# A change to a kernel

A Trainium2 kernel in raw Bass. Each change is traced through the code before it is run; then its result is given, and at the end why.

## The inputs

From the reference program:

~~~python
kernel_name = 'mk_recurrent_d1_jaxref_r4_34a3f0'
~~~

The reference program's inputs, by name, type and shape:

~~~text
L0_attn_x: float32 [4, 2048, 256]
L0_attn_Wq: float32 [256, 256]
L0_attn_bq: float32 [256]
L0_attn_Wk: float32 [256, 256]
L0_attn_bk: float32 [256]
L0_attn_Wv: float32 [256, 256]
L0_attn_bv: float32 [256]
L0_attn_gamma: float32 [1]
L0_ffn_w_gate: float32 [704, 256]
L0_ffn_w_up: float32 [704, 256]
L0_ffn_w_down: float32 [256, 704]
~~~

## The kernel

This version passes the check below. Parts that the changes do not touch are left out, as marked.

~~~python
from contextlib import ExitStack
import concourse.bass as bass
from concourse import mybir
from concourse.alu_op_type import AluOpType as ALU
ACT = mybir.ActivationFunctionType
AX = mybir.AxisListType
F32 = mybir.dt.float32
F16 = mybir.dt.float16
BF16 = mybir.dt.bfloat16
P = 128
D = 256
I = 704
BATCHES = 4
TOKENS = 2048
ROWS = BATCHES * TOKENS
PAIRS = ROWS // (2 * P)
PB = TOKENS // (2 * P)
BLK = 16
XB = D // BLK
HB = I // BLK
CH = I // 2
CB = CH // BLK
KD = D // P
NCH = 2 * I // P
LOCH = NCH // 2
GUR = 2 * I // P
R0 = (GUR + 1) // 2
RING = 12
TRING = 14
GRING = 10
ENDS = PB - 2
LEADA, LEADB, LEADN, LEADT, LAGH, LAGE = 3, 2, 2, 1, 2, PB + 3
EPS_LN = 1e-5
EPS_SUM = 1e-6
TIE = 1.0 + 2.0 ** -22
BIG = 2.0 ** 22
CUT = 1.5 * BIG
XSCALE = 256.0
WTOP = 1024.0
HTOP = 256.0
MTOP = 1024.0
def build(nc, x, Wq, bq, Wk, bk, Wv, bv, gamma, w_gate, w_up, w_down, out):
    xf = x.rearrange("b c d -> (b c) d").rearrange("(u p j) d -> u p (j d)", p=P, j=2)
    of = out.rearrange("b c d -> (b c) d").rearrange("(u p j) d -> u p (j d)", p=P, j=2)
    with ExitStack() as ctx:
        def sb(name, shape, dt=F32):
            return ctx.enter_context(nc.sbuf_tensor(name, shape, dt))
        def ps(name, shape, dt=F32):
            return ctx.enter_context(nc.psum_tensor(name, shape, dt))
        def sem(name):
            return ctx.enter_context(nc.semaphore(name))
        GU = ps("GU", [P, 2, 2, 512])
        TR = ps("TR", [P, 2, 1024], F16)
        DS = ps("DS", [P, 512])
        G = ps("G", [P, 512])
# ... lines 56 to 68 left out
        bbc = sb("bbc", [P, 2, D])
# ... lines 70 to 123 left out
        t1q, t1k, prod = HLs, As, wqkv
# ... lines 125 to 128 left out
        raw = sb("raw", [P, KD, D])
# ... lines 130 to 155 left out
        DN = I + 64
# ... lines 157 to 166 left out
        S = {n: sem(n) for n in names}
        def wait(eng, name, value):
            if not (isinstance(value, int) and value <= 0):
                eng.wait_ge(S[name], value)
        def wait_apart(eng, name, value):
            eng.wait_ge(S["consts"], 1)
            wait(eng, name, value)
        def ring(t, u, n):
            if isinstance(u, int):
                return t[:, u % n]
            k = t[:, bass.ds(u % n, 1)]
            dims = "b c" if len(t.shape) == 4 else "b c d"
            return k.rearrange(f"p a {dims} -> p (a b) {dims[2:]}")
        def rows(t, u):
            if isinstance(u, int):
                return t[u]
            return t[bass.ds(u.with_bounds(min_val=0, max_val=PAIRS - 1), 1)].rearrange("o p n -> p (o n)")
        def in_order(ap):
            return ap.rearrange("p (n e k) -> p n e k", e=2, k=BLK)
        def paired(ap):
            return ap.rearrange("p (n k e) -> p n k e", k=BLK, e=2)
        def paired_in_order(ap):
            return ap.rearrange("p (n k e) -> p n e k", k=BLK, e=2)
        def per_block(ap):
            return ap.rearrange("p (n e) -> p n e", e=2)
        def spread(ap, blks):
            return ap.rearrange("p (n o e) -> p n o e", o=1, e=2).broadcast_to([P, blks // 2, BLK, 2])
        def spread_in_order(ap, blks):
            return ap.rearrange("p (n e o) -> p n e o", o=1, e=2).broadcast_to([P, blks // 2, 2, BLK])
        ASKS = {(-1, 1, 2): "gram0_first", (0, 0, 1): "gram0_last", (0, 1, 2): "gram1", (1, 1, 0): "turn",
                (2, 0, 0): "t1q", (2, 1, 0): "t1k", (3, 0, 0): "cols", (3, 0, 2): "norms", (3, 1, 2): "raw",
                (4, 0, 2): "tailor", (4, 1, 2): "product", (5, 1, 2): "high_low", (6, 0, 1): "row"}
        ANSWERS = {(0, 1, 0): "gram0", (1, 0, 0): "sums", (1, 0, 1): "gram1", (1, 1, 1): "turn", (2, 0, 2): "t1q",
                   (2, 1, 1): "t1k", (3, 0, 1): "cols", (3, 1, 1): "norms", (4, 0, 1): "raw", (4, 1, 0): "tailor",
                   (5, 0, 1): "product", (6, 0, 0): "high_low", (6, 0, 1): "row"}
        ASKS_END = {(-1, 1, 2): "gram0_first", (0, 0, 0): "gram0_last", (0, 1, 0): "gram1", (1, 0, 1): "turn",
                    (1, 1, 1): "t1q", (2, 0, 0): "t1k", (2, 0, 2): "cols", (2, 1, 1): "norms", (3, 0, 0): "raw",
                    (3, 0, 2): "tailor", (3, 1, 1): "product", (5, 1, 2): "high_low_row"}
        ANSWERS_END = {(0, 0, 2): "gram0", (0, 1, 2): "gram1", (1, 0, 0): "sums", (1, 1, 0): "turn", (1, 1, 2): "t1q",
                       (2, 0, 1): "t1k", (2, 1, 0): "cols", (2, 1, 2): "norms", (3, 0, 1): "raw", (3, 1, 0): "tailor",
                       (3, 1, 2): "product", (5, 1, 2): "high_low_row"}
        def at_step(table, table_end, b, at):
            return (table_end if isinstance(b, int) and b == BATCHES - 1 else table).get(at)
        def own_value(eng, value, low, high):
            r = eng.alloc_register()
            eng.reg_add(r, value, 0)
            return eng.snap(r, min_val=low, max_val=high)
        def drive(eng, iteration):
            for p in range(-LEADT, PB + 4):
                iteration(p, p % 2, 0, p - PB + 3)
            with eng.Fori(1, BATCHES - 1) as b:
                for i in range(4, PB + 4):
                    iteration(b * PB + i, i % 2, b, i - PB + 3)
            for p in range(3 * PB + 4, PAIRS + 1):
                iteration(p, p % 2, BATCHES - 1, p - 4 * PB + 3)
            for p in range(PAIRS + 1, PAIRS + LAGE + 1):
                iteration(p, p % 2, BATCHES - 1, p - 4 * PB + 3, tail=True, h_at=p if p == PAIRS + 1 else None)
        def active(p, tail, h_at):
            if tail:
                on = dict.fromkeys(("xf", "xa", "xb", "xn", "xt", "m", "mb"), False)
                return on | dict(h=h_at is not None, e=p - LAGE < PAIRS, o=True)
            if isinstance(p, int):
                has = lambda u: 0 <= u < PAIRS
                return dict(xf=has(p + LEADA + 1), xa=has(p + LEADA), xb=has(p + LEADB), xn=has(p + LEADN), xt=has(p + LEADT), m=has(p), mb=has(p - 1),
                            h=has(p - LAGH), e=has(p - LAGE), o=has(p - LAGE - 1))
            return dict.fromkeys(("xf", "xa", "xb", "xn", "xt", "m", "mb", "h", "e", "o"), True)
        def at_end(p):
            return isinstance(p, int) and p - LAGE - 1 >= PAIRS - ENDS
        def end_row(p):
            return xend[p - (LAGE + 1) - (PAIRS - ENDS)]
        def pending(p):
            before = active(p - 1, False, None)
            return before["e"] and before["m"]
        def s_bank(k, j, m_on):
            return DS[:, D:2 * D] if m_on else GU[:, j, k, 0:D]
        def w_units():
            out_ = []
            for r0, r1 in ((0, R0), (R0, GUR)):
                out_.append((wraw[:, r0 * D:r1 * D], [paired(gun[q][:, r0 * D:r1 * D]) for q in range(2)], (r1 - r0) * XB))
            off = [0, 64]
            both = [wn[:, 2 * GUR * D + 2 * q * DN:2 * GUR * D + 2 * (q + 1) * DN]
                    .rearrange("p (n i) -> p n i", n=2)[:, :, off[q]:off[q] + I] for q in range(2)]
            out_.append((draw, both, 4 * CB))
            return out_
        def gate_up_copies(r):
            wview = wgu[:, :, :, :, :].rearrange("p q k m n -> p (q k) m n")
            tv = GU[:, r % 2, 0, :].rearrange("p (c n) -> p c n", c=4)
            b0, b1 = 8 * r, 8 * r + 8
            while b0 < b1:
                e = min(b1, (b0 // CB + 1) * CB)
                yield (wview[:, :, b0 // CB, b0 % CB * BLK:(b0 % CB + e - b0) * BLK],
                       tv[:, :, (b0 - 8 * r) * BLK:(e - 8 * r) * BLK])
                b0 = e
        def down_slots(p, j):
            n = 2 * p + j if isinstance(p, int) else -1
            return list(enumerate(down_groups()))[2 * n:2 * n + 2] if 0 <= n < len(down_groups()) // 2 else []
        def down_groups():
            total = NCH + LOCH + 1
            return [(n, c0, min(8, total - c0)) for n in range(2) for c0 in range(0, total, 8)]
        def down_columns(n, c):
            if c < 6:
                return dn[0][n][:, c * P:(c + 1) * P]
            if c < NCH:
                return dn[0][n][:, c * P - I:(c + 1) * P - I]
            return dn[1][n][:, (c - NCH) * P:(c - NCH + 1) * P]
        block = ctx.enter_context(nc.Block())
        @block.sync
        def _(sp):
            wr = wraw.rearrange("p (r d) -> p r d", d=D)
            def load_x(u, k):
                wait(sp, "xs_done", u - 1)
                sp.dma_start(xin[:, k].rearrange("p j d -> p (j d)"), rows(xf, u)).then_inc(S[f"x_in{k}"], 16)
            load_x(0, 0)
            sp.dma_start(wr[:, 0:5, :], w_gate[0:640].rearrange("(r p) d -> p r d", p=P)).then_inc(S["w_in0"], 16)
            sp.dma_start(wr[0:64, 5, :], w_gate[640:704]).then_inc(S["w_in0"], 16)
            sp.dma_start(wr[64:128, 5, :], w_up[0:64]).then_inc(S["w_in0"], 16)
            sp.dma_start(wr[:, 6:11, :], w_up[64:704].rearrange("(r p) d -> p r d", p=P)).then_inc(S["w_in1"], 16)
            load_x(1, 1)
            sp.dma_start(draw.rearrange("p (n i) -> p n i", n=2),
                         w_down.rearrange("(n p) i -> p n i", p=P)).then_inc(S["w_in2"], 16)
            sp.dma_start(wqkv[:, 0], Wq.rearrange("(k p) d -> p k d", p=P)).then_inc(S["small_w"], 16)
            sp.dma_start(wqkv[:, 1], Wk.rearrange("(k p) d -> p k d", p=P)).then_inc(S["small_w"], 16)
            sp.dma_start(wvx[:, :, 0:D], Wv.rearrange("(k p) d -> p k d", p=P)).then_inc(S["small_w"], 16)
            sp.dma_start(brow[:, 0], bq.rearrange("(o d) -> o d", o=1)).then_inc(S["small_w"], 16)
            sp.dma_start(brow[:, 1], bk.rearrange("(o d) -> o d", o=1)).then_inc(S["small_w"], 16)
            sp.dma_start(bbc[:, 0], bq.rearrange("(o d) -> o d", o=1).broadcast_to([P, D])).then_inc(S["small_w"], 16)
            sp.dma_start(bbc[:, 1], bk.rearrange("(o d) -> o d", o=1).broadcast_to([P, D])).then_inc(S["small_w"], 16)
            sp.dma_start(gam[:, :], gamma.rearrange("(o d) -> o d", o=1).broadcast_to([P, 1])).then_inc(S["small_w"], 16)
            for k in range(KD):
                sp.dma_start(bcol[:, k:k + 1], bq[k * P:(k + 1) * P].rearrange("(p o) -> p o", o=1)).then_inc(S["small_w"], 16)
                sp.dma_start(bcol[:, 2 + k:3 + k], bk[k * P:(k + 1) * P].rearrange("(p o) -> p o", o=1)).then_inc(S["small_w"], 16)
                sp.dma_start(wvx[:, k, D:D + 1], bv[k * P:(k + 1) * P].rearrange("(p o) -> p o", o=1)).then_inc(S["small_w"], 16)
            load_x(2, 0)
            def iteration(p, k, b=0, i=-1, tail=False, h_at=None):
                on = active(p, tail, h_at)
                if on["xf"]:
                    load_x(p + LEADA + 1, (k + LEADA + 1) % 2)
                if isinstance(p, int) and p == PAIRS - 1:
                    for name, value in (("xs_done", PAIRS), ("xlo", PAIRS), ("xt_d", PAIRS), ("xg_d", PAIRS)):
                        sp.wait_ge(S[name], value)
                    for z in range(ENDS):
                        sp.dma_start(xend[z], rows(xf, PAIRS - ENDS + z)).then_inc(S["xend_in"], 16)
                if on["e"] and not (isinstance(p, int) and p - LAGE >= PAIRS - ENDS):
                    ke = (k + LAGE) % 2
                    sp.dma_start(xe[:, ke], rows(xf, p - LAGE)).then_inc(S[f"xe_in{ke}"], 16)
                if on["o"]:
                    e = p - LAGE - 1
                    wait(sp, "o_d", e + 1)
                    ko = (k + LAGE + 1) % 2
                    sp.dma_start(rows(of, e), end_row(p) if at_end(p) else o[:, ko]).then_inc(S[f"out_d{ko}"], 16)
            drive(sp, iteration)
            sp.wait_ge(S["out_d0"], 8 * PAIRS)
            sp.wait_ge(S["out_d1"], 8 * PAIRS)
        @block.gpsimd
        def _(pool):
            g = nc.gpsimd
            g.memset(id16[:, :], 0.0).then_inc(S["consts"], 1)
            g.memset(id32[:, :], 0.0).then_inc(S["consts"], 1)
            g.memset(half[:, :], -0.5).then_inc(S["consts"], 1)
            pool.wait_ge(S["consts"], 3)
            g.affine_select(out=id16[:, :], in_=id16[:, :], compare_op=ALU.not_equal, fill=1.0, base=0,
                            pattern=[[-1, P]], channel_multiplier=1).then_inc(S["consts"], 1)
            g.affine_select(out=id32[:, :], in_=id32[:, :], compare_op=ALU.not_equal, fill=1.0, base=0,
                            pattern=[[-1, P]], channel_multiplier=1).then_inc(S["consts"], 1)
            pool.wait_ge(S["ones"], 1)
            def w_divide(z):
                src, _, blks = w_units()[z]
                pool.wait_ge(S["wrrd"], z + 1)
                if z == 2:
                    pool.wait_ge(S["wgd"], 1)
                g.tensor_tensor(paired_in_order(w_t[z][:, 0:blks * BLK]), in_order(src),
                                spread_in_order(wrr[:, 96 * z:96 * z + blks], blks), ALU.mult).then_inc(S["wtd"], 1)
            def x_rstd(p):
                u = p + LEADA
                wait(pool, "var_e", u + 1)
                wait(pool, "xs_done", u)
                g.tensor_tensor(rs[:, :], ve[:, :], half[:, 0:2], ALU.pow).then_inc(S["rstd"], 1)
                wait(pool, "rstd", u + 1)
                wait(pool, "var_m", u + 1)
                g.tensor_tensor(x_shift[:, :], nm[:, :], rs[:, :], ALU.mult).then_inc(S["nb_d"], 1)
            def x_low(p, k):
                u, q = p + LEADA, (k + LEADA) % 2
                wait(pool, "xhi", u + 1)
                slot = ring(xnat, u, RING)
                g.tensor_tensor(slot[:, :, D:2 * D], xs[:, q], slot[:, :, 0:D], ALU.subtract).then_inc(S["xlo"], 1)
            def x_divide(p, k):
                u, q = p + LEADA, (k + LEADA) % 2
                wait(pool, "xrr_d", u + 1)
                wait(pool, "xg_d", u)
                g.tensor_tensor(paired_in_order(xt[:, :]), in_order(xs[:, q].rearrange("p j d -> p (j d)")),
                                spread_in_order(xrr[:, :], 2 * XB), ALU.mult).then_inc(S["xt_d"], 1)
# ... lines 358 to 360 left out
            w_divide(1)
            pool.wait_ge(S["wmaxd"], 2)
            g.partition_all_reduce(wall[:, :], wmax[:, :], P, bass.bass_isa.ReduceOp.max).then_inc(S["walld"], 1)
            x_divide(-3, 1)
            x_rstd(-2)
# ... lines 366 to 369 left out
            def norm_products(b):
                for z, (t1, wT) in enumerate(((t1q, wqT), (t1k, wkT))):
                    wait(pool, "t1_ev", 2 * b + 2)
                    g.tensor_tensor(prod[:, z], t1[:, :, :], wT[:, :, :], ALU.mult).then_inc(S["prod1"], 1)
                    wait(pool, "prod1", 2 * b + z + 1)
                    g.tensor_tensor(prod[:, z, 0], prod[:, z, 0], prod[:, z, 1], ALU.add).then_inc(S["prod_d"], 1)
            def iteration(p, k, b=0, i=-1, tail=False, h_at=None):
                on = active(p, tail, h_at)
                if i == 3:
                    wait(pool, "gram_d", 2 * b + 2)
                if on["mb"]:
                    u, q = p - 1, (k + 1) % 2
                    wait(pool, "hrr_d", u + 1)
                    wait(pool, "hg_d", u)
                    g.tensor_tensor(paired(ht[:, 0:2 * I]), paired(h[:, q]), spread(hrr[:, q], 4 * CB),
                                    ALU.mult).then_inc(S["ht_d"], 1)
                last_batch = isinstance(b, int) and b == BATCHES - 1
                if on["xa"]:
                    x_low(p, k)
                    x_divide(p, k)
                if on["o"]:
                    e, ko = p - LAGE - 1, (k + LAGE + 1) % 2
                    wait(pool, "y_d", 2 * e + 2)
                    if at_end(p):
                        pool.wait_ge(S["xend_in"], 16 * ENDS)
                        g.tensor_tensor(end_row(p), y[:, ko], end_row(p), ALU.add).then_inc(S["o_d"], 1)
                    else:
                        wait(pool, f"xe_in{ko}", 8 * (e - ko) + 16)
                        wait(pool, f"out_d{ko}", 8 * (e - ko))
                        g.tensor_tensor(o[:, ko], y[:, ko], xe[:, ko], ALU.add).then_inc(S["o_d"], 1)
                if on["xf"]:
                    x_rstd(p + 1)
                if i == 2:
                    norm_products(b)
                if i == (2 if last_batch else 3):
                    wait(pool, "nrm2", b + 1)
                    g.tensor_tensor(inv[:, :], nrm[:, :], half[:, :], ALU.pow).then_inc(S["inv_d"], 1)
                if i == (3 if last_batch else 5):
                    wait_apart(pool, "mtop_d", b + 1)
                    g.partition_all_reduce(mall[:, :], mtop[:, :], P, bass.bass_isa.ReduceOp.max).then_inc(S["mall_d"], 1)
            drive(pool, iteration)
        @block.scalar
        def _(act):
            a = nc.scalar
            def w_abs(z):
                _, _, blks = w_units()[z]
                act.wait_ge(S["wtd"], z + 1)
                if z == 2:
                    act.wait_ge(S["wgd"], 1)
                a.activation(w_T[z][:, 0:blks * BLK], w_t[z][:, 0:blks * BLK], ACT.Abs, scale=BIG).then_inc(S["wTd"], 1)
            def gate_up_out(r):
                act.wait_ge(S["w_tr"], r + 1)
                for dst, src in gate_up_copies(r):
                    last = a.copy(dst, src)
                last.then_inc(S["w_ev"], 1)
            def attention_weights_out():
                for i, dst in enumerate((wqT, wkT)):
                    act.wait_ge(S["a_tr"], i + 1)
                    a.copy(dst[:, :, :], G[:, :].rearrange("p (k n) -> p k n", k=KD)).then_inc(S["a_ev"], 1)
                act.wait_ge(S["wvs_mm"], 1)
                a.copy(wvs[:, :], G[:, 0:D + 2]).then_inc(S["wvs_ev"], 1)
            def silu(p, j, c):
                n = 4 * p + 2 * j + c
                wait(act, "gu_d", n + 1)
                wait(act, "h_d", n - 1)
                if isinstance(n, int) and n == 0:
                    act.wait_ge(S["wkapd"], 1)
                a.activation(sil[:, c], GU[:, c, 0, 0:CH], ACT.Silu, scale=wkap[:, 0:1]).then_inc(S["sil_d"], 1)
            def hidden_out(p, j):
                n = 2 * (p - LAGH) + j
                wait(act, "down_d", n - 1)
                wait(act, "hA_tr", n + 1)
                a.copy(hqT[:, j, 0:6], TR[:, j, 0:6 * P].rearrange("p (c m) -> p c m", m=P)).then_inc(S["hA_ev"], 1)
                wait(act, "hB_tr", n + 1)
                a.copy(hqT[:, j, 6:NCH], TR[:, 1 - j, 0:5 * P].rearrange("p (c m) -> p c m", m=P)).then_inc(S["hB_ev"], 1)
            def xn_out(u, at, j, done):
                rows_ = ring(xnT, u, TRING)[:, j].rearrange("p (z m) t -> p z m t", m=KD)
                from_ = TR[:, j, 512:1024].rearrange("p (z m t) -> p z m t", z=2, m=KD)
                for m in range(KD):
                    last = a.activation(rows_[:, :, m], from_[:, :, m], ACT.Copy, accum_out=xsum[:, m, at + j:at + j + 1])
                last.then_inc(S[done], 1)
            def rows_out(p, k, j, n_on, e_on, b, i):
                q = (k + LEADT) % 2
                wait(act, "x_tr", 2 * (p + LEADT) + j + 1)
                wait(act, "gu_d", 4 * (p + LEADT - 1))
                last = a.copy(xqT[:, q, j], TR[:, j, 0:512].rearrange("p (c m) -> p c m", m=P))
                if not n_on:
# ... lines 457 to 463 left out
            def g_out(p, k, j, e_on):
                u = p - LAGH
                wait(act, "down_d", 2 * u + j + 1)
                if e_on:
                    wait(act, "y_d", 2 * (p - LAGE))
                a.activation(ring(gring, u, GRING)[:, j], DS[:, 0:D], ACT.Silu,
                             scale=hun[:, (k - LAGH) % 2, j:j + 1]).then_inc(S["g_d"], 1)
            def x_abs(p, k):
                u = p + LEADB
                wait(act, "xt_d", u + 1)
                wait(act, "xg_d", u)
                a.activation(xT[:, :], xt[:, :], ACT.Abs, scale=BIG).then_inc(S["xT_d"], 1)
            def h_abs(p):
                wait(act, "ht_d", p)
                wait(act, "hg_d", p - 1)
                a.activation(hT[:, 0:2 * I], ht[:, 0:2 * I], ACT.Abs, scale=BIG).then_inc(S["hT_d"], 1)
# ... lines 480 to 504 left out
            def down_out(p, j):
                for i, (n, c0, nc_) in down_slots(p, j):
                    act.wait_ge(S["w_tr"], GUR + i + 1)
                    a.copy(wdT[:, c0:c0 + nc_, n * P:(n + 1) * P],
                           TR[:, (i + j) % 2, 0:nc_ * P].rearrange("p (c m) -> p c m", m=P)).then_inc(S["w_ev"], 1)
            def iteration(p, k, b=0, i=-1, tail=False, h_at=None):
                on = active(p, tail, h_at)
                h_p = p if h_at is None else h_at
                if i == 3:
                    wait(act, "gram_d", 2 * b + 2)
                if on["xa"]:
                    x_norm(p, k)
                if on["m"]:
                    silu(p, 0, 0)
                down_out(p, 0)
                if on["h"]:
                    hidden_out(h_p, 0)
                if on["xb"]:
                    x_abs(p, k)
                if on["m"]:
                    silu(p, 0, 1)
                if on["mb"]:
                    h_abs(p)
                if on["xt"]:
                    rows_out(p, k, 0, on["xn"], on["e"], b, i)
                if on["h"]:
                    g_out(h_p, k, 0, on["e"])
                if on["m"]:
                    silu(p, 1, 0)
                down_out(p, 1)
                if on["h"]:
                    hidden_out(h_p, 1)
                if on["m"]:
                    silu(p, 1, 1)
                if on["xt"]:
                    rows_out(p, k, 1, on["xn"], on["e"], b, i)
                if on["h"]:
                    g_out(h_p, k, 1, on["e"])
# ... lines 543 to 547 left out
        def _(dve):
# ... lines 549 to 560 left out
            def x_front(p, k):
                u, q = p + LEADA, (k + LEADA) % 2
                dve.wait_ge(S[f"x_in{q}"], 8 * (u - q) + 16)
                for j in range(2):
                    v.bn_stats(st[:, j], xin[:, q, j]).then_inc(S["stats"], 1)
            def x_var(p, part):
                u = p + LEADA
                if part == 0:
                    for j in range(2):
                        v.bn_aggr(mv[:, j], st[:, j]).then_inc(S["aggr"], 1)
                if part == 1:
                    wait(dve, "aggr", 2 * u + 2)
                    wait(dve, "nb_d", u)
                    v.tensor_scalar(nm[:, :], mv[:, :, 0], -1.0, None, ALU.mult).then_inc(S["var_m"], 1)
                    v.tensor_scalar(ve[:, :], mv[:, :, 1], EPS_LN, 1.0 / XSCALE ** 2, ALU.add, ALU.mult).then_inc(S["var_e"], 1)
            def x_scales(p, k, part):
                u, q = p + LEADA, (k + LEADA) % 2
                if part == 0:
                    wait(dve, "xs_done", u + 1)
                    v.tensor_reduce(xam[:, :], xs[:, q].rearrange("p j (b k) -> p (j b) k", b=XB), AX.X, ALU.max, apply_absolute_value=True).then_inc(S["xamax"], 1)
                if part == 1:
                    wait(dve, "xamax", u + 1)
                    v.tensor_scalar(xss[:, q], xam[:, :], TIE / 6.0, 1e-12 * XSCALE, ALU.mult, ALU.max).then_inc(S["xss_d"], 1)
                if part == 2:
                    wait(dve, "xss_d", u + 1)
                    wait(dve, "xt_d", u)
                    v.reciprocal(xrr[:, :], xss[:, q]).then_inc(S["xrr_d"], 1)
                    v.tensor_scalar(xs1[:, q], xss[:, q], -1.0, None, ALU.mult).then_inc(S["xs1_d"], 1)
                if part == 3:
                    wait(dve, "xs1_d", u + 1)
                    v.scalar_tensor_tensor(xs2[:, q], xss[:, q], -1.0, xs1[:, q], ALU.mult, ALU.subtract).then_inc(S["xs2_d"], 1)
            def x_round(p, k, part):
                u, q = p + LEADB, (k + LEADB) % 2
                if part == 0:
                    wait(dve, "xT_d", u + 1)
                    v.scalar_tensor_tensor(xt[:, :], xT[:, :], CUT, xt[:, :], ALU.max, ALU.add).then_inc(S["xw_d"], 1)
                if part == 1:
                    wait(dve, "xw_d", u + 1)
                    v.scalar_tensor_tensor(xg[:, :], xT[:, :], CUT, xt[:, :], ALU.max, ALU.subtract).then_inc(S["xg_d"], 1)
                if part == 2:
                    wait(dve, "xg_d", u + 1)
# ... lines 602 to 606 left out
            def h_mul(p, k, j, c):
                n = 4 * p + 2 * j + c
                wait(dve, "sil_d", n + 1)
                if j == 0 and c == 0:
                    wait(dve, "ht_d", p - 1)
                v.scalar_tensor_tensor(h[:, k, (2 * j + c) * CH:(2 * j + c + 1) * CH], GU[:, c, 1, 0:CH], wkap[:, 0:1],
                                       sil[:, c], ALU.mult, ALU.mult).then_inc(S["h_d"], 1)
            def h_scales(p, k, part):
                u, q = p, k
                if part == 0:
                    wait(dve, "h_d", 4 * u + 4)
                    v.tensor_reduce(per_block(ham[:, :]), paired_in_order(h[:, q]), AX.X, ALU.max,
                                    apply_absolute_value=True).then_inc(S["ham_d"], 1)
                if part == 1:
                    wait(dve, "ham_d", u + 1)
                    v.tensor_scalar(hss[:, :], ham[:, :], TIE / 6.0, 1e-12, ALU.mult, ALU.max).then_inc(S["hss_d"], 1)
                if part == 2:
                    wait(dve, "hss_d", u + 1)
                    v.reciprocal(hrr[:, q], hss[:, :]).then_inc(S["hrr_d"], 1)
            def h_parts(p, k, part):
                u, q = p - 1, (k + 1) % 2
                if part == 0:
                    v.tensor_reduce(hmx[:, :], hss[:, :].rearrange("p (j b) -> p j b", j=2), AX.X, ALU.max).then_inc(S["hmx_d"], 1)
                if part == 1:
                    wait(dve, "hmx_d", u + 1)
                    v.reciprocal(hbe[:, :], hmx[:, :]).then_inc(S["hbe_d"], 1)
                    wait(dve, "g_d", 2 * (u - 1))
                    v.tensor_scalar(hun[:, q], hmx[:, :], wkap[:, 1:2], None, ALU.mult).then_inc(S["hun_d"], 1)
                if part == 2:
                    wait(dve, "hbe_d", u + 1)
                    v.tensor_tensor(hsp[:, :].rearrange("p (j b) -> p j b", j=2), hss[:, :].rearrange("p (j b) -> p j b", j=2),
                                    hbe[:, :].rearrange("p (j o) -> p j o", o=1).broadcast_to([P, 2, HB]), ALU.mult).then_inc(S["hsp_d"], 1)
                if part == 3:
                    wait(dve, "hsp_d", u + 1)
                    v.tensor_scalar(hs1[:, q], hsp[:, :], -HTOP, None, ALU.mult).then_inc(S["hs1_d"], 1)
                if part == 4:
                    wait(dve, "hs1_d", u + 1)
                    v.scalar_tensor_tensor(hs2[:, q], hsp[:, :], -HTOP, hs1[:, q], ALU.mult, ALU.subtract).then_inc(S["hs2_d"], 1)
            def h_round(p, k, part):
                u, q = p - 1, (k + 1) % 2
                if part == 0:
                    wait(dve, "hT_d", u + 1)
                    v.scalar_tensor_tensor(ht[:, 0:2 * I], hT[:, 0:2 * I], CUT, ht[:, 0:2 * I], ALU.max, ALU.add).then_inc(S["hw_d"], 1)
                if part == 1:
                    wait(dve, "hw_d", u + 1)
                    v.scalar_tensor_tensor(hg[:, 0:2 * I], hT[:, 0:2 * I], CUT, ht[:, 0:2 * I], ALU.max, ALU.subtract).then_inc(S["hg_d"], 1)
                if part >= 2:
                    j = part - 2
# ... lines 655 to 660 left out
            def e_mul(p, k, j, m_on):
                e = p - LAGE
                n = 2 * e + j
                wait(dve, "s_d", n + 1)
                wait(dve, "g_d", n + 1)
                if j == 0:
                    wait(dve, "o_d", e - 1)
                v.scalar_tensor_tensor(y[:, (k + LAGE) % 2, j * D:(j + 1) * D], s_bank(k, j, m_on), unm[:, 0:1],
                                       ring(gring, e, GRING)[:, j], ALU.mult, ALU.mult).then_inc(S["y_d"], 1)
            def answer(b, step):
                down = 1.0 / XSCALE ** 2
                if step in ("gram0", "gram1"):
                    m = int(step == "gram1")
                    wait(dve, "gram_d", 2 * b + m + 1)
                    v.tensor_scalar(HLs[:, m], G[:, D:2 * D], down, None, ALU.mult).then_inc(S["gram_e1"], 1)
                    wait(dve, "gram_e1", 2 * b + m + 1)
                    if m:
# ... lines 678 to 680 left out
                if step == "sums":
                    wait(dve, "x_ev", 2 * ((b + 1) * PB - 1))
                    v.tensor_reduce(ssum[:, :], xsum[:, :, :], AX.X, ALU.add).then_inc(S["sum_rd"], 1)
                    wait(dve, "sum_rd", b + 1)
                    v.tensor_scalar(scol[:, :], ssum[:, :], 1.0 / XSCALE, None, ALU.mult).then_inc(S["sum_ev"], 1)
                if step == "turn":
                    wait(dve, "lh_tr", b + 1)
# ... lines 688 to 713 left out
                if step == "tailor":
# ... lines 715 to 722 left out
                    wait(dve, "den2", b + 1)
                    v.tensor_scalar(den[:, :], den[:, :], float(D), None, ALU.add).then_inc(S["den3"], 1)
                    wait(dve, "den3", b + 1)
                    v.reciprocal(den[:, :], den[:, :]).then_inc(S["den4"], 1)
                    wait(dve, "den4", b + 1)
                    v.tensor_scalar(gt[:, :], den[:, :], gam[:, 0:1], None, ALU.mult).then_inc(S["gt_d"], 1)
                    wait(dve, "gt_d", b + 1)
                    v.tensor_tensor(gi[:, :], gt[:, :], inv[:, 0:2], ALU.mult).then_inc(S["gi_d"], 1)
                    v.tensor_scalar(rt[:, :], gt[:, :], wvs[:, D:D + 1], None, ALU.mult).then_inc(S["rt_d"], 1)
                    for i in range(2):
                        v.scalar_tensor_tensor(mt[:, i, i * P:(i + 1) * P], wvs[:, i * P:(i + 1) * P], gt[:, i:i + 1], id32[:, :],
# ... lines 734 to 737 left out
                if step == "product":
# ... lines 739 to 747 left out
                    wait(dve, "mt_d", 4 * b + 4)
                    v.tensor_reduce(mtop[:, :], mt[:, :, :], AX.XY, ALU.max, apply_absolute_value=True).then_inc(S["mtop_d"], 1)
                if step in ("high_low", "high_low_row"):
                    wait(dve, "mall_d", b + 1)
                    v.tensor_scalar(unm[:, :], mall[:, :], 1.0 / (MTOP * XSCALE), None, ALU.mult).then_inc(S["kap1"], 1)
                    v.reciprocal(kap[:, :], mall[:, :]).then_inc(S["kap1"], 1)
                    wait(dve, "kap1", 2 * b + 2)
                    v.tensor_scalar(kap[:, :], kap[:, :], MTOP, None, ALU.mult).then_inc(S["kap_d"], 1)
                    wait(dve, "kap_d", b + 1)
                    wait(dve, "m_tr", b + 1)
                    gm = G[:, :].rearrange("p (k n) -> p k n", k=KD)
                    v.tensor_scalar(Mx[:, 0], gm, kap[:, 0:1], None, ALU.mult).then_inc(S["mhi_d"], 1)
                    wait(dve, "mhi_d", b + 1)
                    v.scalar_tensor_tensor(Mx[:, 1], gm, kap[:, 0:1], Mx[:, 0], ALU.mult, ALU.subtract).then_inc(S["mats"], 1)
                if step in ("row", "high_low_row"):
                    wait(dve, "r_tr", b + 1)
                    v.tensor_scalar(Rx[0:1, :], G[0:1, 0:D], kap[0:1, 0:1], None, ALU.mult).then_inc(S["rhi_d"], 1)
                    wait(dve, "rhi_d", b + 1)
                    v.scalar_tensor_tensor(Rx[32:33, :], G[0:1, 0:D], kap[0:1, 0:1], Rx[0:1, :], ALU.mult,
                                           ALU.subtract).then_inc(S["mats"], 1)
            def w_scales(z):
                src, _, blks = w_units()[z]
                own = slice(96 * z, 96 * z + blks)
                dve.wait_ge(S[f"w_in{z}"], 48 if z == 0 else 16)
                v.tensor_reduce(wam[:, own], src.rearrange("p (b k) -> p b k", k=BLK),
                                AX.X, ALU.max, apply_absolute_value=True).then_inc(S["wamax"], 1)
                dve.wait_ge(S["wamax"], z + 1)
                v.tensor_scalar(wss[:, own], wam[:, own], TIE / 6.0, 1e-12, ALU.mult, ALU.max).then_inc(S["wssd"], 1)
                dve.wait_ge(S["wssd"], z + 1)
                v.reciprocal(wrr[:, own], wss[:, own]).then_inc(S["wrrd"], 1)
            def w_largest():
                for m, own in enumerate((slice(0, GUR * XB), slice(192, 192 + 4 * CB))):
                    v.tensor_reduce(wmax[:, m:m + 1], wam[:, own], AX.X, ALU.max).then_inc(S["wmaxd"], 1)
            def w_parts():
                dve.wait_ge(S["walld"], 1)
                v.tensor_scalar(wbeta[:, :], wall[:, :], 6e-12, 1.0 / WTOP, ALU.max, ALU.mult).then_inc(S["wbet"], 1)
                dve.wait_ge(S["wbet"], 1)
                v.tensor_scalar(wkap[:, 0:1], wbeta[:, 0:1], 1.0 / (XSCALE * TIE * TIE), None, ALU.mult).then_inc(S["wkapd"], 1)
                v.tensor_scalar(wkap[:, 1:2], wbeta[:, 1:2], 1.0 / (HTOP * TIE * TIE), None, ALU.mult).then_inc(S["bpre"], 1)
                v.reciprocal(wall[:, :], wbeta[:, :]).then_inc(S["wbet"], 1)
                dve.wait_ge(S["wbet"], 2)
# ... lines 789 to 796 left out
            def w_round(z):
                _, _, blks = w_units()[z]
                n = blks * BLK
                dve.wait_ge(S["wTd"], z + 1)
                v.scalar_tensor_tensor(w_t[z][:, 0:n], w_T[z][:, 0:n], CUT, w_t[z][:, 0:n], ALU.max, ALU.add).then_inc(S["wwd"], 1)
                dve.wait_ge(S["wwd"], z + 1)
                if z == 2:
                    dve.wait_ge(S["wlod"], 1)
                v.scalar_tensor_tensor(w_g[z][:, 0:n], w_T[z][:, 0:n], CUT, w_t[z][:, 0:n], ALU.max, ALU.subtract).then_inc(S["wgd"], 1)
            def gate_up_out(r):
                dve.wait_ge(S["w_tr"], r + 1)
                for dst, src in gate_up_copies(r):
                    last = v.tensor_copy(dst, src)
                last.then_inc(S["wd_ev"], 1)
            def w_scaled(z):
                _, dst, blks = w_units()[z]
                dve.wait_ge(S["wgd"], z + 1)
                dve.wait_ge(S["ws2d"], z + 1)
                for part, scales, done in ((0, ws1, "whid"), (1, ws2, "wlod")):
                    v.tensor_tensor(dst[part], paired(w_g[z][:, 0:blks * BLK]),
                                    spread(scales[:, 96 * z:96 * z + blks], blks), ALU.mult).then_inc(S[done], 1)
            x_front(-3, 1)
            dve.wait_ge(S["stats"], 2)
            for part in range(2):
                x_var(-3, part)
            w_scales(0)
            w_scales(1)
            for part in range(4):
                x_scales(-3, 1, part)
            w_scales(2)
            w_largest()
            x_front(-2, 0)
            dve.wait_ge(S["stats"], 4)
            for part in range(2):
                x_var(-2, part)
            dve.wait_ge(S["small_w"], 16 * (8 + 3 * KD))
            v.tensor_scalar(bcolc[:, :], bcol[:, :], float(TOKENS), None, ALU.mult).then_inc(S["bpre"], 1)
            v.tensor_scalar(cbq[:, :], brow[:, 0], float(TOKENS), None, ALU.mult).then_inc(S["bpre"], 1)
            w_round(0)
            w_round(1)
            w_parts()
            w_scaled(0)
            w_scaled(1)
            gate_up_out(1)
            for part in range(4):
                x_scales(-2, 0, part)
            gate_up_out(3)
            for part in range(3):
                x_round(-2, 0, part)
            gate_up_out(5)
            x_front(-1, 1)
            dve.wait_ge(S["stats"], 6)
            for part in range(2):
                x_var(-1, part)
            gate_up_out(7)
            gate_up_out(9)
            w_round(2)
# ... lines 854 to 857 left out
            dve.wait_ge(S["bpre"], 8)
            def iteration(p, k, b=0, i=-1, tail=False, h_at=None):
                on = active(p, tail, h_at)
                def attention(j, c):
                    step = at_step(ANSWERS, ANSWERS_END, b, (i, j, c))
                    if step in ("high_low", "high_low_row"):
                        wait(dve, "y_d", 2 * b * PB)
                    if step:
                        answer(b, step)
# ... lines 867 to 911 left out
                if on["e"] and on["m"]:
                    e_mul(p, k, 0, True)
                if on["xb"]:
                    x_round(p, k, 2)
# ... lines 916 to 918 left out
                if on["mb"]:
                    h_round(p, k, 2)
                if on["m"]:
                    h_mul(p, k, 1, 1)
                attention(1, 1)
                if on["mb"]:
                    h_round(p, k, 3)
                if on["m"]:
                    h_scales(p, k, 0)
                if on["e"] and not on["m"]:
                    e_mul(p, k, 1, False)
                attention(1, 2)
                if on["m"]:
                    h_scales(p, k, 1)
                    h_scales(p, k, 2)
            drive(dve, iteration)
        @block.tensor
        def _(pe):
            t = nc.tensor
            pe.wait_ge(S["consts"], 5)
            pe.wait_ge(S["ones"], 2)
            pe.wait_ge(S["small_w"], 16 * (8 + 3 * KD))
            pe.wait_ge(S["bpre"], 3)
            for i in range(2):
                if i:
                    pe.wait_ge(S["a_ev"], i)
                for k in range(KD):
                    for n in range(KD):
                        last = t.transpose(G[:, k * D + n * P:k * D + (n + 1) * P], wqkv[:, i, n, k * P:(k + 1) * P], id32[:, :])
                last.then_inc(S["a_tr"], 1)
            pe.wait_ge(S["a_ev"], 2)
            for m in range(KD):
                last = t.matmul(G[:, 0:D + 2], ones32[:, :], wvx[:, m], start=(m == 0), stop=(m == KD - 1))
            last.then_inc(S["wvs_mm"], 1)
            for r in range(GUR):
                pe.wait_ge(S["whid"], 1 if r < R0 else 2)
                pe.wait_ge(S["wlod"], 1 if r < R0 else 2)
                if r >= 2:
                    pe.wait_ge(S["wd_ev" if r % 2 else "w_ev"], r // 2)
                for q in range(2):
                    for c in range(KD):
                        z = q * KD + c
                        last = t.matmul(GU[:, r % 2, 0, z * P:(z + 1) * P], gun[q][:, r * D + c * P:r * D + (c + 1) * P],
                                        perm16[:, :], start=True, stop=True)
                last.then_inc(S["w_tr"], 1)
            pe.wait_ge(S["bpre"], 8)
# ... lines 965 to 967 left out
            def down_transposes(p, j):
                for i, (n, c0, nc_) in down_slots(p, j):
                    pe.wait_ge(S["whid"], 3)
                    pe.wait_ge(S["wlod"], 3)
                    pe.wait_ge(S["dupd"], 4)
                    pe.wait_ge(S["x_ev"], 2 * (p + LEADT) + j)
                    pe.wait_ge(S["w_ev"], (GUR + 1) // 2 + i - i % 2)
                    for c in range(nc_):
                        last = t.transpose(TR[:, (i + j) % 2, c * P:(c + 1) * P], down_columns(n, c0 + c), id16[:, :])
                    last.then_inc(S["w_tr"], 1)
            def hidden_transposes(p, k, j, c, x_on):
# ... lines 979 to 984 left out
                if (j, c) == (0, 0):
                    if isinstance(u, int) and u == 0:
                        pe.wait_ge(S["x_ev"], 2 * (LAGH + LEADT) - 1)
                    else:
                        wait(pe, "hB_ev", 2 * u)
                if (j, c) == (0, 1):
                    if isinstance(u, int) and u + LAGH + LEADT > PAIRS:
                        wait(pe, "hA_ev", 2 * u)
                    else:
                        wait(pe, "x_ev", 2 * (u + LAGH + LEADT))
                if (j, c) == (1, 0):
                    wait(pe, "hB_ev", 2 * u + 1)
                if (j, c) == (1, 1):
                    if x_on:
                        wait(pe, "x_ev", 2 * (u + LAGH + LEADT) + 1)
                    else:
                        wait(pe, "hA_ev", 2 * u + 1)
                for z in (range(6) if c == 0 else range(6, NCH)):
                    zz = z if c == 0 else z - 6
                    last = t.transpose(TR[:, bank, zz * P:(zz + 1) * P], hq[:, q, j, z * P:(z + 1) * P], id16[:, :])
                last.then_inc(S["hA_tr" if c == 0 else "hB_tr"], 1)
            def row_transposes(p, k, j, h_on, n_on):
                u, q = p + LEADT, (k + LEADT) % 2
# ... lines 1008 to 1026 left out
            def norm_transposes(u, j):
                slot = ring(xnat, u, RING)
                for z in range(4):
                    last = t.transpose(TR[:, j, (4 + z) * P:(5 + z) * P], slot[:, j, z * P:(z + 1) * P], id16[:, :])
                return last
            def gate_up(p, k, j, c):
                n = 4 * p + 2 * j + c
                if c == 0:
                    wait(pe, "x_ev", 2 * p + 1 + j)
                wait(pe, "h_d", n - 1)
                terms = [(0, 0), (1, 0), (1, 1)]
                for i, (a_, b_) in enumerate(terms):
                    for kc in range(KD):
                        for m in range(2):
                            last = t.matmul(GU[:, c, m, 0:CH], xqT[:, k, j, 2 * a_ + kc], wgu[:, b_, kc, 2 * m + c],
                                            start=(i == 0 and kc == 0), stop=(i == 2 and kc == KD - 1))
                last.then_inc(S["gu_d"], 1)
            def down_product(p, k, j, m_on):
                n = 2 * (p - LAGH) + j
                wait(pe, "hA_ev", n + 1)
                wait(pe, "hB_ev", n + 1)
                wait(pe, "g_d", n)
                wait(pe, "y_d", 2 * (min(p, PAIRS) if isinstance(p, int) else p) - 2 * LAGE + (j if m_on else 0))
                for z in range(NCH):
                    t.matmul(DS[:, 0:D], hqT[:, j, z], wdT[:, z], start=(z == 0), stop=False)
                for z in range(LOCH + 1):
                    last = t.matmul(DS[:, 0:D], hqT[:, j, LOCH + z], wdT[:, NCH + z], start=False, stop=(z == LOCH))
                last.then_inc(S["down_d"], 1)
            def s_product(p, k, j, b, first, m_on):
                e = p - LAGE
                n = 2 * e + j
                bank = s_bank(k, j, m_on)
                if m_on:
                    wait(pe, "g_d", 2 * (p - LAGH) + j + 1)
                elif p == PAIRS:
                    pe.wait_ge(S["h_d"], 4 * PAIRS)
                else:
                    wait(pe, "y_d", n - 3)
                if first:
                    wait(pe, "mats", 2 * b + 2)
                slot = ring(xnT, e, TRING)
                for i, (a_, b_) in enumerate(((1, 0), (0, 0), (0, 1))):
                    for kc in range(KD):
                        t.matmul(bank, slot[:, j, 2 * a_ + kc], Mx[:, b_, kc], start=(i == 0 and kc == 0), stop=False)
                t.matmul(bank, lift[:, :], Rx[:, :], start=False, stop=True).then_inc(S["s_d"], 1)
            def tile(first, n):
                return ring(xnat, first + n // 2, RING)[:, n % 2]
            def ask(b, step):
                tiles = TOKENS // P
                if step in ("gram0_first", "gram0_last", "gram1"):
                    first = b * PB if isinstance(b, int) else own_value(pe, b * PB, PB, (BATCHES - 2) * PB)
                    m = int(step == "gram1")
                    n0, n1 = {"gram0_first": (0, PB), "gram0_last": (PB, tiles), "gram1": (0, tiles)}[step]
                    wait(pe, "xlo", b * PB + n1 // 2)
                    wait(pe, "xhi", b * PB + n1 // 2)
                    wait(pe, *(("gram_e2", 2 * b + 1) if m else ("mats", 2 * b)))
                    for n in range(n0, n1):
                        x_ = tile(first, n)
                        last = t.matmul(G[:, m * P:2 * D], x_[:, m * P:(m + 1) * P], x_[:, m * P:2 * D],
                                        start=(n == 0), stop=(n == tiles - 1))
                    if n1 == tiles:
                        last.then_inc(S["gram_d"], 1)
                if step == "turn":
                    wait(pe, "gram_e2", 2 * b + 2)
                    for k in range(KD):
                        for c in range(KD):
                            from_ = As if (k, c) == (1, 0) else HLs
                            last = t.transpose(G[:, k * D + c * P:k * D + (c + 1) * P], from_[:, c, k * P:(k + 1) * P], id32[:, :])
                    last.then_inc(S["lh_tr"], 1)
                if step in ("t1q", "t1k"):
                    wT = wqT if step == "t1q" else wkT
                    wait(pe, "G_ev", b + 1)
                    if step == "t1k":
                        wait(pe, "t1_ev", 2 * b + 1)
                    for m in range(KD):
# ... lines 1102 to 1152 left out
                if step in ("row", "high_low_row"):
# ... lines 1154 to 1156 left out
                    last.then_inc(S["r_tr"], 1)
            def iteration(p, k, b=0, i=-1, tail=False, h_at=None):
                on = active(p, tail, h_at)
                h_p = p if h_at is None else h_at
                def attention(j, c):
                    step = at_step(ASKS, ASKS_END, b, (i, j, c))
                    if step:
                        ask(b, step)
                for j in range(2):
                    if on["m"]:
                        gate_up(p, k, j, 0)
                    if j == 0 and not tail and pending(p):
                        s_product(p - 1, 1 - k, 1, b, False, True)
                    if j == 1 and on["e"] and on["m"]:
                        s_product(p, k, 0, b, i == 6, True)
                    down_transposes(p, j)
                    if on["h"]:
                        hidden_transposes(h_p, k, j, 0, on["xt"])
                        hidden_transposes(h_p, k, j, 1, on["xt"])
                    attention(j, 0)
                    if on["m"]:
                        gate_up(p, k, j, 1)
                    if on["xt"]:
                        row_transposes(p, k, j, on["h"], on["xn"])
                    attention(j, 1)
                    if on["h"]:
                        down_product(h_p, k, j, on["m"])
                    if on["e"] and not on["m"]:
                        s_product(p, k, j, b, i == 6 and j == 0, False)
                    attention(j, 2)
# ... lines 1187 to 1191 left out
_INS = ["L0_attn_x", "L0_attn_Wq", "L0_attn_bq", "L0_attn_Wk", "L0_attn_bk", "L0_attn_Wv", "L0_attn_bv",
        "L0_attn_gamma", "L0_ffn_w_gate", "L0_ffn_w_up", "L0_ffn_w_down"]
_OUT = (4, 2048, 256)
def kernel(**inputs):
# ... lines 1196 to 1200 left out
    for name in _INS:
        a = _np.ascontiguousarray(inputs[name])
        arrays[f"in_{name}"] = a
        args.append(nc.dram_tensor(f"in_{name}", a.shape, mybir.dt.from_np(a.dtype), kind="ExternalInput").ap())
    out = nc.dram_tensor("out_0", _OUT, F32, kind="ExternalOutput").ap()
# ... lines 1206 to 1209 left out
~~~

## The check

Each version is built for the chip and then run in the instruction-level simulator with its race detector on. The run must end, and the outputs must be finite and agree with the reference within bounds. A version can fail by a data race, a semaphore race, a deadlock, NaN or inf, wrong values, a read of memory that it has not written, or a refusal by the build. The simulator fills memory that was never written with NaN and refuses most reads of bytes that still belong to an earlier tile.

## Change 1, to the kernel above

~~~diff
--- before.py
+++ after.py
@@ -199,11 +199,10 @@
         ANSWERS = {(0, 1, 0): "gram0", (1, 0, 0): "sums", (1, 0, 1): "gram1", (1, 1, 1): "turn", (2, 0, 2): "t1q",
                    (2, 1, 1): "t1k", (3, 0, 1): "cols", (3, 1, 1): "norms", (4, 0, 1): "raw", (4, 1, 0): "tailor",
                    (5, 0, 1): "product", (6, 0, 0): "high_low", (6, 0, 1): "row"}
-        ASKS_END = {(-1, 1, 2): "gram0_first", (0, 0, 0): "gram0_last", (0, 1, 0): "gram1", (1, 0, 1): "turn",
-                    (1, 1, 1): "t1q", (2, 0, 0): "t1k", (2, 0, 2): "cols", (2, 1, 1): "norms", (3, 0, 0): "raw",
-                    (3, 0, 2): "tailor", (3, 1, 1): "product", (5, 1, 2): "high_low_row"}
-        ANSWERS_END = {(0, 0, 2): "gram0", (0, 1, 2): "gram1", (1, 0, 0): "sums", (1, 1, 0): "turn", (1, 1, 2): "t1q",
-                       (2, 0, 1): "t1k", (2, 1, 0): "cols", (2, 1, 2): "norms", (3, 0, 1): "raw", (3, 1, 0): "tailor",
+        ASKS_END = {(1, 0, 2): "turn", (1, 1, 1): "t1q", (2, 0, 0): "t1k", (2, 0, 2): "cols", (2, 1, 1): "norms",
+                    (3, 0, 0): "raw", (3, 0, 2): "tailor", (3, 1, 1): "product", (5, 1, 2): "high_low_row"}
+        ANSWERS_END = {(1, 0, 0): "sums", (1, 0, 1): "gram1", (1, 1, 0): "turn", (1, 1, 2): "t1q", (2, 0, 1): "t1k",
+                       (2, 1, 0): "cols", (2, 1, 2): "norms", (3, 0, 1): "raw", (3, 1, 0): "tailor",
                        (3, 1, 2): "product", (5, 1, 2): "high_low_row"}
         def at_step(table, table_end, b, at):
             return (table_end if isinstance(b, int) and b == BATCHES - 1 else table).get(at)
@@ -211,16 +210,20 @@
             r = eng.alloc_register()
             eng.reg_add(r, value, 0)
             return eng.snap(r, min_val=low, max_val=high)
+        def batch_step(p):
+            b = max(0, min(BATCHES - 1, (p - 4) // PB))
+            return b, p - (b + 1) * PB + 3
         def drive(eng, iteration):
-            for p in range(-LEADT, PB + 4):
-                iteration(p, p % 2, 0, p - PB + 3)
+            for p in range(-LEADT, PB + 6):
+                iteration(p, p % 2, *batch_step(p))
             with eng.Fori(1, BATCHES - 1) as b:
-                for i in range(4, PB + 4):
-                    iteration(b * PB + i, i % 2, b, i - PB + 3)
-            for p in range(3 * PB + 4, PAIRS + 1):
-                iteration(p, p % 2, BATCHES - 1, p - 4 * PB + 3)
+                for i in range(6, PB + 6):
+                    later, step = batch_step(i)
+                    iteration(b * PB + i, i % 2, b + later, step)
+            for p in range((BATCHES - 1) * PB + 6, PAIRS + 1):
+                iteration(p, p % 2, *batch_step(p))
             for p in range(PAIRS + 1, PAIRS + LAGE + 1):
-                iteration(p, p % 2, BATCHES - 1, p - 4 * PB + 3, tail=True, h_at=p if p == PAIRS + 1 else None)
+                iteration(p, p % 2, *batch_step(p), tail=True, h_at=p if p == PAIRS + 1 else None)
         def active(p, tail, h_at):
             if tail:
                 on = dict.fromkeys(("xf", "xa", "xb", "xn", "xt", "m", "mb"), False)
@@ -1074,7 +1077,7 @@
             def ask(b, step):
                 tiles = TOKENS // P
                 if step in ("gram0_first", "gram0_last", "gram1"):
-                    first = b * PB if isinstance(b, int) else own_value(pe, b * PB, PB, (BATCHES - 2) * PB)
+                    first = b * PB if isinstance(b, int) else own_value(pe, b * PB, PB, (BATCHES - 1) * PB)
                     m = int(step == "gram1")
                     n0, n1 = {"gram0_first": (0, PB), "gram0_last": (PB, tiles), "gram1": (0, tiles)}[step]
                     wait(pe, "xlo", b * PB + n1 // 2)
~~~

### Trace

1. The diff, hunk by hunk.
 - `ASKS_END` loses `gram0_first`, `gram0_last` and `gram1`, and `turn` moves from (1,0,1) to (1,0,2). This touches PE work on `G` and the semaphores `gram_d` and `lh_tr`.
 - `ANSWERS_END` loses `gram0`, and `gram1` moves from (0,1,2) to (1,0,1). This touches DVE reads of `G`, writes of `HLs`, and `gram_e1`/`gram_e2`.
 - New `batch_step(p)` returns a batch number and a step.
 - `drive`: the prologue ends at `PB + 6`, the `Fori` body covers `range(6, PB + 6)` and passes `b + later`, and the static end starts at `(BATCHES - 1) * PB + 6`. All five engines use it, so every ring index and every wait value in an iteration is concerned.
 - `ask`: the upper bound of `own_value` rises from `(BATCHES - 2) * PB` to `(BATCHES - 1) * PB`.

2. Constants: TOKENS 2048 and P 128 give PB = 8. ROWS 8192 gives PAIRS = 32. BATCHES = 4, LEADA = 3, LEADB = LEADN = 2, LEADT = 1, LAGE = 11, ENDS = 6.

3. `batch_step`, by hand. p = -1 gives b = 0, step -6. p = 4 gives (0, -1). p = 11 gives (0, 6). p = 12 gives (1, -1). p = 13 gives (1, 0). p = 30 gives (3, 1), p = 32 gives (3, 3). p = 33 gives (3, 4), and p = 43 clamps to b = 3 with step 14. The former formulas gave the same pairs: p - 5 for batch 0 and p - 29 for batch 3. The static calls pass the result positionally into `b, i`, which matches `iteration(p, k, b=0, i=-1, ...)`.

4. Loop body. i = 6..11 gives `later` = 0 and steps 1..6. i = 12, 13 gives `later` = 1 and steps -1, 0. Is every p visited once? The prologue covers -1..13, b = 1 covers 14..21, b = 2 covers 22..29, and the static end covers 30..32, then the tail 33..43. There are no gaps and no repeats. Parity `i % 2` equals that of p because PB is even.

5. Does batch 3 still get its gram steps? They fall at p = 28 (step -1) and p = 29 (step 0), now inside the loop with `b + 1` = 3 at b = 2. `at_step` sees a non-integer and takes `ASKS`: (-1,1,2), (0,0,1), (0,1,2). DVE takes `ANSWERS` (0,1,0) for `gram0`. The remaining `gram1` answer comes from `ANSWERS_END` (1,0,1) at p = 30, waiting `gram_d` ≥ 2*3+2 = 8. PE has issued that gram1 at p = 29, before the `turn` at (1,0,2), which waits `gram_e2` ≥ 8. Each step occurs once per batch. The gram tail waits `xlo` ≥ 24 + 8 = 32, which `x_low` for u = 31 at p = 28 supplies. The tables agree.

6. `own_value`: with `b + 1` in 2..3, `first` is 16 or 24, within the new bounds 8..24. The prologue's batch 1 passes the integer 8. The ring index runs to 24 + 7 = 31, mod 12, inside `xnat`. The three register allocations per trace are as many as before. This closes with the altered line `own_value(pe, b * PB, PB, (BATCHES - 1) * PB)`.

7. Is `active` right for the new loop trips? For a non-integer p it ends with `return dict.fromkeys(("xf", "xa", "xb", "xn", "xt", "m", "mb", "h", "e", "o"), True)`. No range test is applied, so every lead and lag must stay in 0..31 throughout the loop. For integers, `xf=has(p + LEADA + 1)` is false from p = 28 on and `xa=has(p + LEADA)` is false from p = 29 on.

8. Low side: the first looped p is 14, so e = p - 12 = 2. No underflow occurs.

9. High side, last trip b = 2. Before the change the top p was 16 + 11 = 27, with p + 4 = 31, exactly the last pair. Now the top is 16 + 13 = 29.
 - `xf`: p + 4 is 32 at p = 28 and 33 at p = 29.
 - `xa`: p + 3 is 31 at p = 28 and 32 at p = 29.
 - `xb` and `xn`: p + 2 is at most 31, valid.
 - `xt`: p + 1 = 30, valid.
 The overrun is confined to `xf` and `xa`.

10. What does `xf` do on the sync engine? `load_x(p + LEADA + 1, (k + LEADA + 1) % 2)` waits `xs_done` ≥ u - 1 = 31 at p = 28, then issues `sp.dma_start(xin[:, k]..., rows(xf, u))`. The view `xf` has shape `[32, P, 512]`. `rows` builds `t[bass.ds(u.with_bounds(min_val=0, max_val=PAIRS - 1), 1)]`. The expression is `b * PB + 16`, which is 32 at b = 2, so the source starts at pair 32, one past the last. Each pair is 128*512*4 = 262144 bytes, and the slice lies wholly past x's 8388608 bytes.

11. Does `with_bounds` clamp the value? Nothing printed computes a minimum. It declares 0..31 for the expression, a claim that runtime value 32 now breaks. Whether the builder itself compares that claim with a derivable maximum of 33 is not visible. At run time the value is outside both the tensor and its declared bound either way.

12. Can the wait before it be met? `xs_done` ≥ 31 asks for normalised pairs 0..30. u = 30 is handled at p = 27, a normal iteration, with x_norm partly left out but unchanged. The SP queue therefore reaches the DMA at p = 28. Its `out_d`/`o_d` waits in earlier iterations keep their old values, since e = p - 12 is unchanged. No cycle shows before the bad load.

13. Consequences further on. GpSimd's `x_rstd(p + 1)` handles u = 32 at p = 28 and waits `var_e` ≥ 33. At p = 29 `x_low` would compute pair 32 into `xnat` slot 32 % 12 = 8. At p = 31 SP waits `xs_done` and `xlo` only to PAIRS = 32 before filling `xend`, so work on pair 33 is not covered by those waits. How `xend` aliases other buffers and where DVE calls `x_front` are left out, so no race or hang is claimed. These events also come after the p = 28 load.

14. Store side: `rows(of, e)` has e = p - 12, at most 17 in the loop. `xe` loads use p - 11, at most 18. Both are inside. `at_end` is false for symbolic p, and its first integer use is at p - 12 ≥ 26, that is p = 38, outside the loop.

15. Ranking. The certain fault on every schedule is the looped `load_x` at b = 2, i = 12, reading pair 32 of a 32-pair tensor, followed by pair 33. The likeliest report is an out-of-bounds access. A build refusal over the declared bounds is the second possibility, and a race or hang from the surplus pairs is later and less certain. The table move itself traces clean. The forecast is an access out of bounds.

Verdict before the run: it reads memory that it has not written, or goes out of bounds (chance of passing: 4 in 100).

### Result

The version read memory that it had not written, or went out of bounds.

~~~text
OOBError: RegAP byte_offset=8388608 out of bounds for memref in_L0_attn_x with byte size max_offset=8388608
~~~

## Trying a fix

Steps 9 and 10 found it: offset 8388608 is pair 32 of `in_L0_attn_x`, whose size is 8388608 bytes. The shifted `Fori` range caused it. A repair must make p = 28 and 29 static; this one also sends batch 3's gram steps to the ordinary tables.

~~~diff
--- before.py
+++ after.py
@@ -206,5 +206,5 @@
                        (3, 1, 2): "product", (5, 1, 2): "high_low_row"}
         def at_step(table, table_end, b, at):
-            return (table_end if isinstance(b, int) and b == BATCHES - 1 else table).get(at)
+            return (table_end if isinstance(b, int) and b == BATCHES - 1 and at[0] > 0 else table).get(at)
         def own_value(eng, value, low, high):
             r = eng.alloc_register()
@@ -215,11 +215,11 @@
             return b, p - (b + 1) * PB + 3
         def drive(eng, iteration):
-            for p in range(-LEADT, PB + 6):
+            for p in range(-LEADT, PB + 4):
                 iteration(p, p % 2, *batch_step(p))
             with eng.Fori(1, BATCHES - 1) as b:
-                for i in range(6, PB + 6):
+                for i in range(4, PB + 4):
                     later, step = batch_step(i)
                     iteration(b * PB + i, i % 2, b + later, step)
-            for p in range((BATCHES - 1) * PB + 6, PAIRS + 1):
+            for p in range((BATCHES - 1) * PB + 4, PAIRS + 1):
                 iteration(p, p % 2, *batch_step(p))
             for p in range(PAIRS + 1, PAIRS + LAGE + 1):
~~~

The loop ends at p = 27, where `p + LEADA + 1` is 31, and integer p = 28 and 29 get the range tests of `active`. The test `at[0] > 0` gives batch 3 its gram asks and the gram0 answer from the ordinary tables, once each. The risk is the later gram and turn placement against left-out waits or buffers that alias. The same order already serves the other batches, so a pass is likely. Chance of passing: 88 in 100.

The patched version passed the check.

The run confirms that the patch cures the fault; it was not run on a chip. It gives up the two-pair loop shift but keeps the table move; `later` is now always 0. "A repair must make p = 28 and 29 static" is too strong: looped trips that skipped the `xf` and `xa` work past pair 31 would avoid this read too. "The same order already serves the other batches" holds for the gram steps, but `ASKS` has `turn` at (1,1,0), not (1,0,2).

## Why change 1 failed

The deciding rule comes from the code and the message: a symbolic trip gets no guard, so its leads must stay inside the tensor. Before the change these lines were protected by the loop's own limit, `for i in range(4, PB + 4)`, whose last trip loads pair 31.

On a chip (not run) the DMA would be asked to read past `x`. The Trainium skill's page on debugging hangs names an invalid DMA address as a likely cause of an abort, but whether those bytes are invalid, or whether the surplus work spoils an output, is not settled by the printed lines.

The trace in hindsight. The cause was reached; steps 7, 9 and 10 decided it. Step 14 is false where it says of `at_end` "its first integer use is at p - 12 ≥ 26, that is p = 38": the function is already called with integer p = 12, where `o` is on. 38 is the first p for which it is true. The conclusion about the loop stands. Step 12 is false where it gives the SP queue `out_d` waits in earlier iterations: there SP waits only on `o_d` for a store, and its `out_d` waits come after `drive`. Its conclusion does not rest on them. The doubt in step 11 is settled: the build accepted the expression, and the declared bound did not clamp it at run time. Step 13 touched left-out lines (`xend` aliasing, the DVE call of `x_front`) and claimed nothing from them. Its surplus pairs 32 and 33 are absent from the patched version, whose looped leads end at 31.

To carry over. When iterations move from unrolled code into a runtime loop, add each lead to the loop's largest index, take each lag from its smallest, and compare both with the tensor, because guards such as `has(...)` that apply only to integer indices vanish there. Do not take a declared register bound for a clamp.
